# A change to a kernel

A Trainium2 kernel in Tile for eight cores. Each change is traced through the code before it is run; then its result is given, and at the end why.

## The inputs

From the reference program:

~~~python
kernel_name = 'mk_rec_standalone_d1_rec_r8_16dac0'
~~~

The reference program's inputs, by name, type and shape, before any split over the cores:

~~~text
r_keys: bfloat16 [512, 1024, 64]
r_queries: bfloat16 [512, 64]
L0_rec_W_att: bfloat16 [64, 64]
L0_rec_gru_Wx: bfloat16 [64, 192]
L0_rec_gru_Wh: bfloat16 [64, 192]
L0_rec_gru_b_in: bfloat16 [192]
L0_rec_gru_b_rec: bfloat16 [192]
L0_rec_agru_Wx: bfloat16 [64, 128]
L0_rec_agru_Wh: bfloat16 [64, 128]
L0_rec_agru_b: bfloat16 [128]
~~~

## The kernel

This version passes the check below.

~~~python
from concourse import bass, mybir
from concourse.masks import make_identity
from concourse.kernels.custom_comms.mesh import tile_mesh_allgather_device
A = mybir.AluOpType
F = mybir.ActivationFunctionType
BF = mybir.dt.bfloat16
F16 = mybir.dt.float16
F32 = mybir.dt.float32
AX = mybir.AxisListType
T = 1024
L = 76
NCH = 12
NSTEP = 188
GC = 6
SB = 4
TAIL = 28
GN = GC * 32
PAIRS = 32
TOL = 2.0 ** -7
NEVAL = 3
NSAMP = 64
NB = 4
def input_shard_spec():
    s = ("core_a", "core_b", "hbm")
    return {"r_keys": (s, None, None), "r_queries": (s, None)}
def kernel(tc, ins, outs):
    nc = tc.nc
    keys = ins["r_keys"]
    with tc.sbuf_pool(name="const", bufs=1) as cp, tc.sbuf_pool(name="gall", bufs=1) as gp:
        def bd(name, src, ngate, q):
            t = cp.tile([128, ngate, 128], BF, name=name)
            nc.vector.memset(t[:], 0.0)
            v = src[:, :].rearrange("e (g u) -> e g u", g=ngate)
            q.dma_start(out=t[0:64, :, 0:64], in_=v)
            q.dma_start(out=t[64:128, :, 64:128], in_=v)
            return t
        G = gp.tile([128, T, 32], F16, name="G")
        mm = nc.tensor.matmul
        kw = dict(skip_group_check=True)
        ET = mybir.EngineType
        sc_pool = tc.psum_pool(name="scp", bufs=1)
        sc = sc_pool.__enter__().tile([128, T], F32, name="sc")
        with (
            tc.sbuf_pool(name="xp", bufs=1) as xp,
            tc.sbuf_pool(name="stg", bufs=3) as stg,
            tc.sbuf_pool(name="wk", bufs=2) as wk,
            tc.psum_pool(name="psg", bufs=1) as psg,
        ):
            identb = cp.tile([128, 128], BF, name="identb")
            make_identity(nc, identb[:])
            WX = bd("WX", ins["L0_rec_gru_Wx"], 3, nc.scalar)
            WH = bd("WH", ins["L0_rec_gru_Wh"], 3, nc.scalar)
            def bias(name, src, ngate, q):
                t = cp.tile([128, ngate], BF, name=name)
                v = src[:].rearrange("(g u) -> u g", g=ngate)
                with nc.allow_non_contiguous_dma("a few bias values"):
                    for h in range(2):
                        q.dma_start(out=t[h * 64:(h + 1) * 64, :], in_=v)
                return t
            brow = cp.tile([128, 128], BF, name="brow")
            ones = cp.tile([128, GN], BF, name="ones")
            nc.vector.memset(brow[:], 0.0)
            nc.vector.memset(ones[:], 1.0)
            b_h = ins["L0_rec_gru_b_in"][128:192].rearrange("(o h u) -> o h u", o=1, h=1)
            nc.gpsimd.dma_start(out=brow[0:1, :].rearrange("o (h u) -> o h u", h=2), in_=b_h.broadcast_to([1, 2, 64]))
            bin_ = bias("bin", ins["L0_rec_gru_b_in"], 3, nc.scalar)
            brec = bias("brec", ins["L0_rec_gru_b_rec"], 3, nc.gpsimd)
            X = xp.tile([128, T, 32], BF, name="X")
            kmain = keys[:, 0:NCH * L, :].rearrange("(h i) (k s) e -> k h i s e", h=2, k=NCH)
            ktail = keys[:, NCH * L:T, :].rearrange("(h i) (v u) e -> v h i u e", h=2, v=4)
            sts = {}
            runs = [0] + list(range(SB, L, 2 * SB)) + [L]
            run_of = [n for n in range(len(runs) - 1) for _ in range(runs[n], runs[n + 1])]
            def early(st):
                return st[:, 0:SB].rearrange("p s h e -> p (s h e)").rearrange("p (h s e) -> p h s e", h=2, s=SB)
            def load_x(n, queues):
                lo, hi = runs[n], runs[n + 1]
                sts[n] = []
                for kg in range(NCH // 4):
                    st = stg.tile([128, 2 * SB, 2, 64], BF, name=f"st{kg}")
                    if n == 0:
                        for k4 in range(4):
                            queues[(kg * 4 + k4) % len(queues)].dma_start(
                                out=early(st)[k4 * 32:(k4 + 1) * 32], in_=kmain[kg * 4 + k4, :, :, lo:hi].rearrange("h i s e -> i h s e")
                            )
                        sts[n].append(st)
                        continue
                    for k4 in range(4):
                        for h in range(2):
                            queues[(kg * 8 + k4 * 2 + h) % len(queues)].dma_start(out=st[k4 * 32:(k4 + 1) * 32, 0:hi - lo, h, :], in_=kmain[kg * 4 + k4, h, :, lo:hi])
                    sts[n].append(st)
            def load_tail():
                sts["t"] = stg.tile([128, TAIL, 2, 64], BF, name="stt", bufs=1)
                for v in range(4):
                    for h in range(2):
                        nc.sync.dma_start(out=sts["t"][v * 32:(v + 1) * 32, :, h, :], in_=ktail[v, h])
            load_x(0, [nc.sync, nc.gpsimd])
            ident = cp.tile([128, 128], F16, name="ident")
            nc.vector.tensor_copy(out=ident[:], in_=identb[:])
            bzr = cp.tile([128, 2], F32, name="bzr")
            brh = cp.tile([128, 1], F32, name="brh")
            ab = cp.tile([128, 2], F32, name="ab")
            QW = cp.tile([128, PAIRS + 1, 64], F16, name="QW")
            a16 = cp.tile([64, T], F16, name="a16")
            om32 = cp.tile([64, T], F32, name="om32")
            sel = cp.tile([64, NB, 128], F16, name="sel")
            nc.gpsimd.tensor_copy(
                out=sel[:].rearrange("b i (h u) -> b i h u", h=2),
                in_=ident[0:64, 0:64].rearrange("b (h i) -> b i h", h=2)[:, 0:NB, :].unsqueeze(3).broadcast_to([64, NB, 2, 64]),
            )
            nc.vector.memset(QW[:], 0.0)
            warm = cp.tile([128, 1], F32, name="warm")
            nc.vector.memset(warm[:], 0.0)
            nc.scalar.activation(out=warm[:], in_=warm[:], func=F.Sigmoid)
            nc.vector.tensor_tensor(out=bzr[:], in0=bin_[:, 0:2], in1=brec[:, 0:2], op=A.add)
            nc.vector.tensor_copy(out=brh[:], in_=brec[:, 2:3])
            def late_consts():
                pt = sc[:, 384:512]
                nc.vector.tensor_copy(out=ab[:], in_=abias[:])
                mm(pt[0:64, 0:64], lhsT=wq[:, 0:64], rhs=identb[0:64, 0:64], start=True, stop=True)
                mm(pt[0:64, 64:128], lhsT=wq[:, 64:128], rhs=identb[0:64, 0:64], start=True, stop=True)
                yield
                wT = cp.tile([64, 128], BF, name="wT")
                qT = cp.tile([64, 64], BF, name="qT")
                nc.vector.tensor_copy(out=wT[:, 0:64], in_=pt[0:64, 0:64])
                nc.vector.tensor_copy(out=wT[:, 64:128], in_=pt[0:64, 0:64])
                nc.vector.tensor_copy(out=qT[:], in_=pt[0:64, 64:128])
                yield
                mm(pt[:, 0:64], lhsT=wT[:], rhs=qT[:], start=True, stop=True)
                yield
                for h in range(2):
                    dst = QW[h * 64:(h + 1) * 64].rearrange("p i b -> p (i b)")
                    nc.vector.tensor_copy(out=dst[:, h * 32:h * 32 + 65 * 31 + 1:65], in_=pt[h * 64:(h + 1) * 64, h * 32:h * 32 + 32])
                    yield
            def tx(s, kg):
                if s < SB:
                    for h in range(2):
                        mm(sc[h * 64:h * 64 + 64, s % 2 * 512 + kg * 128:s % 2 * 512 + (kg + 1) * 128], lhsT=early(sts[0][kg])[:, h, s, :], rhs=identb[:], start=True, stop=True)
                    return
                if s < L:
                    src = sts[run_of[s]][kg][:, s - runs[run_of[s]]].rearrange("p h e -> p (h e)")
                elif s < L + TAIL and kg == 0:
                    src = sts["t"][:, s - L].rearrange("p h e -> p (h e)")
                else:
                    return
                mm(sc[:, s % 2 * 512 + kg * 128:s % 2 * 512 + (kg + 1) * 128], lhsT=src, rhs=identb[:], start=True, stop=True)
            def xout(s):
                n, t0, step = (NCH, s, L) if s < L else (4, NCH * L + s - L, TAIL)
                nc.scalar.copy(out=X[:, t0:t0 + (n - 1) * step + 1:step, :], in_=sc[:, s % 2 * 512:s % 2 * 512 + n * 32].rearrange("p (k i) -> p k i", i=32))
            def feed(s):
                if s < L and s in runs and run_of[s] + 2 < len(runs) - 1:
                    load_x(run_of[s] + 2, [nc.sync])
                if s == 8:
                    load_tail()
            def cols(t, g, j):
                t0 = L * GC * g + j
                return t[:, t0:t0 + (GC - 1) * L + 1:L, :]
            def v3(t):
                return t[:].rearrange("p (k i) -> p k i", i=32)
            S = {}
            def new(pool, nm, g, j, dt=F16):
                t = pool.tile([128, GN], dt, name=f"{nm}{g}")
                S[nm, g, j] = t
                return t
            for g in range(2):
                nc.vector.memset(new(wk, "p", g, -1)[:], 0.0)
                nc.vector.memset(new(wk, "zg", g, -1)[:], 0.0)
                t = new(wk, "gi", g, -1)
                nc.vector.memset(t[:], 0.0)
                S["g", g, -1] = v3(t)
            def rx(g, j):
                t = new(psg, "pr", g, j, F32)
                mm(v3(t), lhsT=WX[:, 1, :], rhs=cols(X, g, j), start=True, stop=False, **kw)
            def zx(g, j):
                t = new(psg, "pz", g, j, F32)
                mm(v3(t), lhsT=WX[:, 0, :], rhs=cols(X, g, j), start=True, stop=False, **kw)
            def rzg(g, j):
                mm(S["pr", g, j][:], lhsT=WH[:, 1, :], rhs=S["zg", g, j - 1][:], start=False, stop=False, **kw)
            def rp(g, j):
                mm(S["pr", g, j][:], lhsT=WH[:, 1, :], rhs=S["p", g, j - 1][:], start=False, stop=True, **kw)
            def sx(g, j):
                t = S["pb", g, j] = psg.tile([128, 2, 256], F32, name=f"pb{g}")
                mm(t[:, 1, 0:GN], lhsT=brow[:], rhs=ones[:], start=True, stop=False, **kw)
                mm(t[:, 1, 0:GN].rearrange("p (k i) -> p k i", i=32), lhsT=WX[:, 2, :], rhs=cols(X, g, j), start=False, stop=False, **kw)
            def rhg(g, j):
                mm(S["pb", g, j][:, 0, 0:GN].rearrange("p (k i) -> p k i", i=32), lhsT=WH[:, 2, :], rhs=S["g", g, j - 1], start=False, stop=True, **kw)
            def zgm(g, j):
                mm(v3(S["pz", g, j]), lhsT=WH[:, 0, :], rhs=S["g", g, j - 1], start=False, stop=True, **kw)
            def gg(g, j):
                if j == 0:
                    return
                dst = S["g", g, j - 1] = cols(G, g, j - 1)
                if j == NSTEP:
                    dst = v3(S["end"][g])
                nc.vector.tensor_tensor(out=dst, in0=v3(S["zg", g, j - 1]), in1=v3(S["p", g, j - 1]), op=A.add)
            def r(g, j):
                nc.scalar.activation(out=new(wk, "r", g, j)[:], in_=S["pr", g, j][:], func=F.Sigmoid, bias=bzr[:, 1:2])
            def z(g, j):
                nc.scalar.activation(out=new(wk, "z", g, j)[:], in_=S["pz", g, j][:], func=F.Sigmoid, bias=bzr[:, 0:1])
            def m1(g, j):
                nc.vector.scalar_tensor_tensor(out=new(wk, "m", g, j)[:], in0=S["pb", g, j][:, 0, 0:GN], scalar=brh[:], in1=S["r", g, j][:], op0=A.add, op1=A.mult)
            def im(g, j):
                mm(S["pb", g, j][:, 1, 0:GN], lhsT=ident[:], rhs=S["m", g, j][:], start=False, stop=True, **kw)
            def zn(g, j):
                nc.vector.tensor_scalar(out=new(wk, "zn", g, j)[:], in0=S["z", g, j][:], scalar1=-1.0, scalar2=1.0, op0=A.mult, op1=A.add)
            def zg(g, j):
                nc.gpsimd.tensor_tensor(out=v3(new(wk, "zg", g, j)), in0=v3(S["z", g, j]), in1=S["g", g, j - 1], op=A.mult)
            def p(g, j):
                nc.vector.scalar_tensor_tensor(out=new(wk, "p", g, j)[:], in0=S["pb", g, j][:, 1, 0:GN], scalar=0.0, in1=S["zn", g, j][:], op0=A.max, op1=A.mult)
            period = [
                (p, 0, 0), (xout, 0, 0), (im, 1, 1), (zg, 1, 1), (rx, 1, 2), (zn, 1, 1), (rzg, 0, 1), (rp, 0, 1), (gg, 0, 1), (sx, 0, 1),
                (p, 1, 1), (r, 0, 1), (zgm, 0, 1), (rhg, 0, 1), (rzg, 1, 2), (z, 0, 1), (rp, 1, 2), (gg, 1, 2), (zx, 1, 2), (sx, 1, 2),
                (m1, 0, 1), (r, 1, 2), (rhg, 1, 2), (zg, 0, 1), (zgm, 1, 2), (zn, 0, 1), (zx, 0, 2), (im, 0, 1), (m1, 1, 2), (z, 1, 2),
                (tx, 0, 0), (tx, 2, 0), (rx, 0, 2), (tx, 1, 0),
            ]
            PF = 2
            dg = gp.tile([128, NCH - 1, 32], F16, name="dg")
            dd = gp.tile([128, NCH - 1, 32], F32, name="dd")
            S["end"] = [gp.tile([128, GN], F16, name=f"end{g}") for g in range(2)]
            load_x(1, [nc.sync])
            AX_ = bd("AWX", ins["L0_rec_agru_Wx"], 2, nc.sync)
            AH = bd("AWH", ins["L0_rec_agru_Wh"], 2, nc.sync)
            abias = bias("abias", ins["L0_rec_agru_b"], 2, nc.sync)
            wq = cp.tile([64, 128], BF, name="wq")
            nc.sync.dma_start(out=wq[:, 0:64], in_=ins["L0_rec_W_att"][:, :])
            nc.sync.dma_start(out=wq[:, 64:128], in_=ins["r_queries"][:, :])
            late = late_consts()
            pieces = [
                (0, 112, 1, 114), (112, 20, 6, 134), (568, 20, 6, 134), (132, 24, 5, 158), (512, 24, 6, 158), (968, 24, 1, 158),
                (156, 32, 5, NSTEP + 2), (536, 32, 6, NSTEP + 2), (992, 32, 1, NSTEP + 2),
            ]
            todo = [(i,) + pc for pc in pieces for i in range(PAIRS)]
            def logit(m):
                if todo and m >= todo[0][4]:
                    i, t0, n, nk, _ = todo.pop(0)
                    o, v = (sc[:, t0:t0 + n], G[:, t0:t0 + n, i]) if nk == 1 else (
                        sc[:, t0:t0 + nk * L].rearrange("b (k j) -> b k j", j=L)[:, :, 0:n],
                        G[:, t0:t0 + nk * L, i].rearrange("p (k j) -> p k j", j=L)[:, :, 0:n],
                    )
                    mm(o, lhsT=QW[:, i:i + 2, :].rearrange("p i b -> p (i b)"), rhs=v, start=i == 0, stop=i == PAIRS - 1, **kw)
            with tc.manual_schedule(engines={ET.PE, ET.Activation, ET.DVE, ET.Pool}):
                for s in range(PF):
                    feed(s)
                    for kg in range(3):
                        tx(s, kg)
                    if s + 1 < PF:
                        xout(s)
                for m in range(-2, NSTEP + 2):
                    s = m + 2 + PF
                    feed(s)
                    if m >= 24:
                        next(late, None)
                    for op, g, o in period:
                        j = m + o
                        if op is tx:
                            if s < L + TAIL:
                                tx(s, g)
                            logit(m)
                        elif op is xout:
                            if s - 1 < L + TAIL:
                                xout(s - 1)
                        elif 0 <= j < NSTEP or (op is gg and j == NSTEP):
                            op(g, j)
            for g in range(2):
                n = GC - g
                t0 = g * GC * L + NSTEP - 1
                nc.gpsimd.tensor_tensor(
                    out=dg[:, g * GC:g * GC + n, :], in0=v3(S["end"][g])[:, 0:n, :], in1=G[:, t0:t0 + (n - 1) * L + 1:L, :], op=A.subtract
                )
            nc.gpsimd.tensor_tensor(out=dd[:], in0=dg[:], in1=dg[:], op=A.mult)
            for g in range(2):
                nc.vector.tensor_copy(out=cols(G, g, NSTEP - 1), in_=v3(S["end"][g]))
            while todo:
                logit(NSTEP + 2)
        def gs(i, half):
            return G[:, half * 512:(half + 1) * 512, i]
        HT = cp.tile([128, PAIRS], BF, name="HT")
        with tc.tile_pool(name="dr", bufs=1, space=bass.MemoryType.DRAM) as dr:
            aD = dr.tile([2, PAIRS, T], F16, name="aD")
            oD = dr.tile([2, PAIRS, T], F32, name="oD")
            def softmax(lg):
                with tc.sbuf_pool(name="att", bufs=1) as at:
                    mx = at.tile([64, 1], F32, name="mx")
                    sm = at.tile([64, 1], F32, name="sm")
                    rs = at.tile([64, 1], F32, name="rs")
                    ex = at.tile([64, 1024], F32, name="ex")
                    nc.vector.reduce_max(out=mx[:], in_=lg[0:64, :], axis=AX.X)
                    nc.vector.tensor_scalar(out=mx[:], in0=mx[:], scalar1=-1.0, scalar2=None, op0=A.mult)
                    nc.scalar.activation(out=ex[:], in_=lg[0:64, :], func=F.Exp, bias=mx[:], accum_out=sm[:])
                    nc.vector.reciprocal(out=rs[:], in_=sm[:])
                    nc.scalar.activation(out=warm[0:64, :], in_=sm[:], func=F.Sigmoid)
                    nc.vector.tensor_scalar(out=a16[:], in0=ex[:], scalar1=rs[:], scalar2=None, op0=A.mult)
                    nc.sync.dma_start(out=aD[:, :, :].rearrange("h i t -> (h i) t"), in_=a16[:])
                    nc.vector.tensor_scalar(out=om32[:], in0=a16[:], scalar1=-1.0, scalar2=1.0, op0=A.mult, op1=A.add)
                    nc.sync.dma_start(out=oD[:, :, :].rearrange("h i t -> (h i) t"), in_=om32[:])
            softmax(sc)
            sc_pool.__exit__(None, None, None)
            mags = cp.tile([128, 4], F32, name="mags")
            nc.vector.reduce_max(out=mags[:, 0:1], in_=dd[:].rearrange("p k i -> p (k i)"), axis=AX.X)
            ge = cp.tile([128, 2], F32, name="ge")
            for g in range(2):
                nc.vector.reduce_max(out=ge[:, g:g + 1], in_=S["end"][g][:], axis=AX.X, apply_absolute_value=True)
            nc.vector.reduce_max(out=mags[:, 1:2], in_=ge[:], axis=AX.X)
            nc.vector.tensor_tensor(out=mags[:, 1:2], in0=mags[:, 1:2], in1=mags[:, 1:2], op=A.mult)
            acc = cp.tile([128, NSAMP], F32, name="acc")
            def fixed_point(neval):
                nc.vector.memset(acc[:], 0.0)
                with (
                    tc.sbuf_pool(name="ab", bufs=2) as pa_,
                    tc.sbuf_pool(name="kk", bufs=1) as kp,
                    tc.sbuf_pool(name="tmp", bufs=3) as tp,
                    tc.psum_pool(name="aps2", bufs=1) as ps,
                ):
                    K = [[kp.tile([128, T + 1], F16, name=f"k{l}_{n}") for n in range(4)] for l in range(NB)]
                    for l in range(NB):
                        for n in range(4):
                            nc.vector.memset(K[l][n][:, 0:1], 0.0)
                    al, om = {}, {}
                    def load_a(i):
                        al[i] = pa_.tile([128, T], F16, name=f"al{i % NB}")
                        om[i] = pa_.tile([128, T], F32, name=f"om{i % NB}")
                        if i < NB:
                            return
                        for h in range(2):
                            hp = slice(h * 64, h * 64 + 64)
                            nc.sync.dma_start(out=al[i][hp], in_=aD[h, i:i + 1, :].broadcast_to([64, T]))
                            nc.sync.dma_start(out=om[i][hp], in_=oD[h, i:i + 1, :].broadcast_to([64, T]))
                    blocks, per = PAIRS // NB, NB * neval
                    keyed = [(-1.0 + l / NB, l, 0) for l in range(NB)]
                    for blk in range(blocks - 2):
                        for e in range(per):
                            keyed.append((blk * per + e, blk * NB + e % NB, 1 + e // NB))
                        for l in range(NB):
                            keyed.append((blk * per + 2.5 * (l + 1) + 0.25, (blk + 1) * NB + l, 0))
                    seq = [(i, ev) for _, i, ev in sorted(keyed)]
                    a0, b0 = PAIRS - 2 * NB, PAIRS - NB
                    seq += [u for l in range(NB) for u in ((a0 + l, 1), (b0 + l, 0))]
                    for ev in range(1, neval):
                        seq += [u for l in range(NB) for u in ((b0 + l, ev), (a0 + l, ev + 1))]
                    seq += [(b0 + l, neval) for l in range(NB)]
                    U = [{} for _ in seq]
                    halves = [slice(0, 512), slice(512, 1024)]
                    def kbuf(i, ev):
                        return K[i % NB][(i // NB % 2) * 2 + ev % 2]
                    def s_spread(n):
                        t = ps.tile([128, T], F32, name="pC" if n % 2 else "pR")
                        for hs in halves:
                            mm(t[:, hs], lhsT=sel[:, n, :], rhs=a16[:, hs], start=True, stop=True)
                        nc.scalar.copy(out=al[n][:], in_=t[:])
                        nc.scalar.activation(out=om[n][:], in_=t[:], func=F.Copy, scale=-1.0, bias=1.0)
                    def s_load(n):
                        i, ev = seq[n]
                        if ev == 1 and i + NB < PAIRS:
                            load_a(i + NB)
                    def s_R(n):
                        i, ev = seq[n]
                        if ev:
                            t = U[n]["R"] = ps.tile([128, T], F32, name="pR")
                            for half, hs in enumerate(halves):
                                mm(t[:, hs], lhsT=AX_[:, 0, :], rhs=gs(i, half), start=True, stop=False)
                            for hs in halves:
                                mm(t[:, hs], lhsT=AH[:, 0, :], rhs=kbuf(i, ev - 1)[:, hs], start=False, stop=True)
                    def s_C(n):
                        i, ev = seq[n]
                        if ev:
                            t = U[n]["C"] = ps.tile([128, T], F32, name="pC")
                            for hs in halves:
                                mm(t[:, hs], lhsT=AH[:, 1, :], rhs=kbuf(i, ev - 1)[:, hs], start=True, stop=True)
                    def s_rc(n):
                        if seq[n][1]:
                            t = U[n]["rc"] = tp.tile([128, T], F16, name="rc", bufs=2)
                            nc.scalar.copy(out=t[:], in_=U[n]["C"][:])
                    def s_r(n):
                        if seq[n][1]:
                            t = U[n]["r"] = tp.tile([128, T], F16, name="ar", bufs=2)
                            nc.scalar.activation(out=t[:], in_=U[n]["R"][:], func=F.Sigmoid, bias=ab[:, 0:1])
                    def s_m(n):
                        if seq[n][1]:
                            t = U[n]["m"] = tp.tile([128, T], F16, name="am", bufs=2)
                            nc.vector.tensor_tensor(out=t[:], in0=U[n]["rc"][:], in1=U[n]["r"][:], op=A.mult)
                    def s_X(n):
                        i, ev = seq[n]
                        t = U[n]["S"] = ps.tile([128, T], F32, name="pS", bufs=2)
                        for half, hs in enumerate(halves):
                            mm(t[:, hs], lhsT=AX_[:, 1, :], rhs=gs(i, half), start=True, stop=ev == 0)
                        if ev:
                            for hs in halves:
                                mm(t[:, hs], lhsT=ident[:], rhs=U[n]["m"][:, hs], start=False, stop=True)
                    def s_c(n):
                        t = U[n]["c"] = tp.tile([128, T], F16, name="ac")
                        nc.scalar.activation(out=t[:], in_=U[n]["S"][:], func=F.Relu, bias=ab[:, 1:2])
                    def s_p(n):
                        t = U[n]["p"] = tp.tile([128, T], F16, name="apc")
                        nc.gpsimd.tensor_tensor(out=t[:], in0=U[n]["c"][:], in1=al[seq[n][0]][:], op=A.mult)
                    def s_scan(n):
                        i, ev = seq[n]
                        nc.vector.tensor_tensor_scan(
                            out=kbuf(i, ev)[:, 1:T + 1], data0=om[i][:], data1=U[n]["p"][:], initial=0.0, op0=A.mult, op1=A.add
                        )
                        U[n] = {}
                    def s_out(n):
                        i, ev = seq[n]
                        if ev == neval:
                            kn, ko = kbuf(i, ev), kbuf(i, ev - 1)
                            nc.gpsimd.tensor_copy(out=HT[:, i:i + 1], in_=kn[:, T:T + 1])
                            d = tp.tile([128, NSAMP], F16, name="d")
                            sl = slice(T // NSAMP, T + 1, T // NSAMP)
                            nc.gpsimd.tensor_tensor(out=d[:], in0=kn[:, sl], in1=ko[:, sl], op=A.subtract)
                            t = U[n]["dd"] = tp.tile([128, NSAMP], F32, name="dd")
                            nc.gpsimd.tensor_tensor(out=t[:], in0=d[:], in1=d[:], op=A.mult)
                    def s_watch(n):
                        if seq[n][1] == neval:
                            nc.vector.tensor_tensor(out=acc[:], in0=acc[:], in1=U[n]["dd"][:], op=A.max)
                    stages = [
                        (s_load, 0), (s_R, 0), (s_rc, 0), (s_m, 1), (s_scan, 3), (s_C, -1), (s_c, 2), (s_r, 0),
                        (s_X, 1), (s_p, 2), (s_out, 4), (s_watch, 5),
                    ]
                    for l in range(NB):
                        load_a(l)
                    with tc.manual_schedule(engines={ET.PE, ET.Activation, ET.DVE, ET.Pool}):
                        for n in range(-2, NB):
                            if n >= 0:
                                s_spread(n)
                                s_p(n)
                                s_scan(n)
                            if n + 2 < NB:
                                s_X(n + 2)
                                s_c(n + 2)
                        for n in range(NB - 1, len(seq) + 5):
                            for st, lag in stages:
                                if NB <= n - lag < len(seq):
                                    st(n - lag)
            fixed_point(NEVAL)
            flag = cp.tile([1, 1], mybir.dt.int32, name="flag")
            def judge():
                with tc.psum_pool(name="chp", bufs=1) as chp, tc.sbuf_pool(name="chs", bufs=1) as chs:
                    nc.vector.reduce_max(out=mags[:, 2:3], in_=acc[:], axis=AX.X)
                    nc.vector.reduce_max(out=mags[:, 3:4], in_=HT[:], axis=AX.X, apply_absolute_value=True)
                    nc.vector.tensor_tensor(out=mags[:, 3:4], in0=mags[:, 3:4], in1=mags[:, 3:4], op=A.mult)
                    m16 = chs.tile([128, 4], BF, name="m16")
                    nc.vector.tensor_copy(out=m16[:], in_=mags[:])
                    pm = chp.tile([1, 4, 128], F32, name="pm")
                    for q in range(4):
                        mm(pm[:, q, :], lhsT=m16[:, q:q + 1], rhs=identb[:], start=True, stop=True)
                    mg = chs.tile([1, 4], F32, name="mg")
                    nc.vector.reduce_max(out=mg[:], in_=pm[:], axis=AX.X)
                    ok = chs.tile([1, 2], F32, name="ok")
                    nc.vector.scalar_tensor_tensor(out=ok[:], in0=mg[:, 1:4:2], scalar=TOL * TOL, in1=mg[:, 0:3:2], op0=A.mult, op1=A.is_ge)
                    nc.vector.tensor_scalar(out=ok[:], in0=ok[:], scalar1=-1.0, scalar2=1.0, op0=A.mult, op1=A.add)
                    nc.vector.scalar_tensor_tensor(out=flag[:], in0=ok[:, 0:1], scalar=2.0, in1=ok[:, 1:2], op0=A.mult, op1=A.add)
                return nc.values_load(flag[0:1, 0:1], min_val=0, max_val=3)
            with tc.If(judge() >= 1):
                fixed_point(2 * NEVAL)
                with tc.If(judge() >= 1):
                    UF = 8
                    with tc.sbuf_pool(name="fs", bufs=1) as fs, tc.psum_pool(name="fp", bufs=1) as fp:
                        gst = fs.tile([128, 32], F16, name="gst")
                        nc.vector.memset(gst[:], 0.0)
                        with tc.For_i(0, T, UF) as t0:
                            st = fs.tile([64, UF, 64], BF, name="fst")
                            nc.sync.dma_start(out=st[:], in_=keys[:, bass.ds(t0, UF), :])
                            px = fp.tile([128, UF, 32], F32, name="px")
                            for u in range(UF):
                                for h in range(2):
                                    hb = slice(h * 32, h * 32 + 32)
                                    mm(px[h * 64:(h + 1) * 64, u, :], lhsT=st[hb, u, :], rhs=identb[hb, hb], start=True, stop=True)
                            xs = fs.tile([128, UF, 32], BF, name="fx")
                            nc.vector.tensor_copy(out=xs[:], in_=px[:])
                            gb = fs.tile([128, UF, 32], F16, name="gb")
                            for u in range(UF):
                                gp_ = gst[:] if u == 0 else gb[:, u - 1, :]
                                pg = [fp.tile([128, 32], F32, name=f"pg{q}") for q in range(4)]
                                mm(pg[3][:], lhsT=brow[:], rhs=ones[:, 0:32], start=True, stop=False)
                                for q, wx, wh in ((0, 0, 0), (1, 1, 1), (2, None, 2), (3, 2, None)):
                                    if wx is not None:
                                        mm(pg[q][:], lhsT=WX[:, wx, :], rhs=xs[:, u, :], start=q < 2, stop=False)
                                    if wh is not None:
                                        mm(pg[q][:], lhsT=WH[:, wh, :], rhs=gp_, start=wx is None, stop=True)
                                z, r, m, zn, zg, p = [fs.tile([128, 32], F16, name=f"f{nm}") for nm in ("z", "r", "m", "zn", "zg", "p")]
                                nc.scalar.activation(out=z[:], in_=pg[0][:], func=F.Sigmoid, bias=bzr[:, 0:1])
                                nc.scalar.activation(out=r[:], in_=pg[1][:], func=F.Sigmoid, bias=bzr[:, 1:2])
                                nc.vector.scalar_tensor_tensor(out=m[:], in0=pg[2][:], scalar=brh[:], in1=r[:], op0=A.add, op1=A.mult)
                                mm(pg[3][:], lhsT=ident[:], rhs=m[:], start=False, stop=True)
                                nc.vector.tensor_scalar(out=zn[:], in0=z[:], scalar1=-1.0, scalar2=1.0, op0=A.mult, op1=A.add)
                                nc.vector.tensor_tensor(out=zg[:], in0=z[:], in1=gp_, op=A.mult)
                                nc.vector.scalar_tensor_tensor(out=p[:], in0=pg[3][:], scalar=0.0, in1=zn[:], op0=A.max, op1=A.mult)
                                nc.vector.tensor_tensor(out=gb[:, u, :], in0=zg[:], in1=p[:], op=A.add)
                            nc.vector.tensor_copy(out=gst[:], in_=gb[:, UF - 1, :])
                            nc.vector.tensor_copy(out=G[:, bass.ds(t0, UF), :], in_=gb[:])
                    with tc.psum_pool(name="aps", bufs=1) as aps:
                        lg = aps.tile([128, T], F32, name="lg")
                        for half in range(2):
                            for i in range(PAIRS):
                                mm(lg[:, half * 512:(half + 1) * 512], lhsT=QW[:, i:i + 2, :].rearrange("p i b -> p (i b)"), rhs=gs(i, half), start=i == 0, stop=i == PAIRS - 1)
                        softmax(lg)
                    with tc.sbuf_pool(name="fs2", bufs=1) as fs, tc.psum_pool(name="fp2", bufs=1) as fp:
                        hst = fs.tile([128, 32], F16, name="hst")
                        nc.vector.memset(hst[:], 0.0)
                        with tc.For_i(0, T, UF) as t0:
                            a8 = fs.tile([128, 32, UF], F16, name="a8")
                            o8 = fs.tile([128, 32, UF], F32, name="o8")
                            for h in range(2):
                                hp = slice(h * 64, h * 64 + 64)
                                with nc.allow_non_contiguous_dma("a few steps of each row"):
                                    nc.sync.dma_start(out=a8[hp], in_=aD[h:h + 1, :, bass.ds(t0, UF)].broadcast_to([64, 32, UF]))
                                    nc.sync.dma_start(out=o8[hp], in_=oD[h:h + 1, :, bass.ds(t0, UF)].broadcast_to([64, 32, UF]))
                            gb = fs.tile([128, UF, 32], F16, name="gb2")
                            nc.vector.tensor_copy(out=gb[:], in_=G[:, bass.ds(t0, UF), :])
                            for u in range(UF):
                                pr, pc, pq = [fp.tile([128, 32], F32, name=f"h{q}") for q in range(3)]
                                mm(pr[:], lhsT=AX_[:, 0, :], rhs=gb[:, u, :], start=True, stop=False)
                                mm(pr[:], lhsT=AH[:, 0, :], rhs=hst[:], start=False, stop=True)
                                mm(pc[:], lhsT=AH[:, 1, :], rhs=hst[:], start=True, stop=True)
                                mm(pq[:], lhsT=AX_[:, 1, :], rhs=gb[:, u, :], start=True, stop=False)
                                r, m, c, ac, oh = [fs.tile([128, 32], F16, name=f"g{nm}") for nm in ("r", "m", "c", "a", "o")]
                                nc.scalar.activation(out=r[:], in_=pr[:], func=F.Sigmoid, bias=ab[:, 0:1])
                                nc.vector.tensor_tensor(out=m[:], in0=pc[:], in1=r[:], op=A.mult)
                                mm(pq[:], lhsT=ident[:], rhs=m[:], start=False, stop=True)
                                nc.scalar.activation(out=c[:], in_=pq[:], func=F.Relu, bias=ab[:, 1:2])
                                nc.vector.tensor_tensor(out=ac[:], in0=c[:], in1=a8[:, :, u], op=A.mult)
                                nc.vector.tensor_tensor(out=oh[:], in0=hst[:], in1=o8[:, :, u], op=A.mult)
                                nc.vector.tensor_tensor(out=hst[:], in0=oh[:], in1=ac[:], op=A.add)
                        nc.vector.tensor_copy(out=HT[:], in_=hst[:])
        with tc.sbuf_pool(name="op", bufs=1) as op, tc.psum_pool(name="ops", bufs=1) as ops:
            every = op.tile([128, 8, PAIRS], BF, name="every")
            tile_mesh_allgather_device(tc, every[:], HT[:], "R p f -> S p R f", replica_groups=[list(range(8))])
            res = op.tile([128, 2, 128], BF, name="res")
            for R in range(2):
                po = ops.tile([128, 128], BF, name=f"po{R}")
                nc.tensor.transpose(po[:], every[:, R * 4:R * 4 + 4, :], identb[:])
                nc.vector.tensor_copy(out=res[:, R, :], in_=po[:])
                ov = outs[0][:, :].rearrange("(R r h i) u -> R r i h u", R=2, r=4, h=2)
                for r4 in range(4):
                    (nc.sync if r4 % 2 else nc.scalar).dma_start(out=ov[R, r4], in_=res[r4 * 32:(r4 + 1) * 32, R, :].rearrange("p (h u) -> p h u", h=2))
~~~

## The check

Each version is built for the chip and then run in the instruction-level simulator with its race detector on. The run must end, and the outputs must be finite and agree with the reference within bounds. A version can fail by a data race, a semaphore race, a deadlock, NaN or inf, wrong values, a read of memory that it has not written, or a refusal by the build. The simulator fills memory that was never written with NaN and refuses most reads of bytes that still belong to an earlier tile. Tile gives a tile its slot at its first write; tiles of one tag take their slots in the order in which the code first writes them, while other ready work may be reordered; a deadlock over slots is found when the kernel is built.

## Change 1, to the kernel above

~~~diff
--- before.py
+++ after.py
@@ -190,8 +190,6 @@
                 if j == 0:
                     return
                 dst = S["g", g, j - 1] = cols(G, g, j - 1)
-                if j == NSTEP:
-                    dst = v3(S["end"][g])
                 nc.vector.tensor_tensor(out=dst, in0=v3(S["zg", g, j - 1]), in1=v3(S["p", g, j - 1]), op=A.add)
             def r(g, j):
                 nc.scalar.activation(out=new(wk, "r", g, j)[:], in_=S["pr", g, j][:], func=F.Sigmoid, bias=bzr[:, 1:2])
@@ -216,7 +214,10 @@
             PF = 2
             dg = gp.tile([128, NCH - 1, 32], F16, name="dg")
             dd = gp.tile([128, NCH - 1, 32], F32, name="dd")
-            S["end"] = [gp.tile([128, GN], F16, name=f"end{g}") for g in range(2)]
+            met = gp.tile([128, NCH - 1, 32], F16, name="met")
+            def joint(g):
+                n, t0 = GC - g, g * GC * L + NSTEP - 1
+                return slice(g * GC, g * GC + n), G[:, t0:t0 + (n - 1) * L + 1:L, :]
             load_x(1, [nc.sync])
             AX_ = bd("AWX", ins["L0_rec_agru_Wx"], 2, nc.sync)
             AH = bd("AWH", ins["L0_rec_agru_Wh"], 2, nc.sync)
@@ -250,6 +251,9 @@
                     feed(s)
                     if m >= 24:
                         next(late, None)
+                    if m in (120, 124):
+                        ks_, v = joint((m - 120) // 4)
+                        nc.gpsimd.tensor_copy(out=met[:, ks_, :], in_=v)
                     for op, g, o in period:
                         j = m + o
                         if op is tx:
@@ -262,14 +266,9 @@
                         elif 0 <= j < NSTEP or (op is gg and j == NSTEP):
                             op(g, j)
             for g in range(2):
-                n = GC - g
-                t0 = g * GC * L + NSTEP - 1
-                nc.gpsimd.tensor_tensor(
-                    out=dg[:, g * GC:g * GC + n, :], in0=v3(S["end"][g])[:, 0:n, :], in1=G[:, t0:t0 + (n - 1) * L + 1:L, :], op=A.subtract
-                )
+                ks_, v = joint(g)
+                nc.gpsimd.tensor_tensor(out=dg[:, ks_, :], in0=v, in1=met[:, ks_, :], op=A.subtract)
             nc.gpsimd.tensor_tensor(out=dd[:], in0=dg[:], in1=dg[:], op=A.mult)
-            for g in range(2):
-                nc.vector.tensor_copy(out=cols(G, g, NSTEP - 1), in_=v3(S["end"][g]))
             while todo:
                 logit(NSTEP + 2)
         def gs(i, half):
@@ -297,12 +296,9 @@
             sc_pool.__exit__(None, None, None)
             mags = cp.tile([128, 4], F32, name="mags")
             nc.vector.reduce_max(out=mags[:, 0:1], in_=dd[:].rearrange("p k i -> p (k i)"), axis=AX.X)
-            ge = cp.tile([128, 2], F32, name="ge")
-            for g in range(2):
-                nc.vector.reduce_max(out=ge[:, g:g + 1], in_=S["end"][g][:], axis=AX.X, apply_absolute_value=True)
-            nc.vector.reduce_max(out=mags[:, 1:2], in_=ge[:], axis=AX.X)
+            nc.vector.reduce_max(out=mags[:, 1:2], in_=met[:].rearrange("p k i -> p (k i)"), axis=AX.X, apply_absolute_value=True)
             nc.vector.tensor_tensor(out=mags[:, 1:2], in0=mags[:, 1:2], in1=mags[:, 1:2], op=A.mult)
-            acc = cp.tile([128, NSAMP], F32, name="acc")
+            acc = cp.tile([128, NB, NSAMP], F16, name="acc")
             def fixed_point(neval):
                 nc.vector.memset(acc[:], 0.0)
                 with (
@@ -338,7 +334,7 @@
                     for ev in range(1, neval):
                         seq += [u for l in range(NB) for u in ((b0 + l, ev), (a0 + l, ev + 1))]
                     seq += [(b0 + l, neval) for l in range(NB)]
-                    U = [{} for _ in seq]
+                    U, far = [{} for _ in seq], {}
                     halves = [slice(0, 512), slice(512, 1024)]
                     def kbuf(i, ev):
                         return K[i % NB][(i // NB % 2) * 2 + ev % 2]
@@ -406,11 +402,12 @@
                             d = tp.tile([128, NSAMP], F16, name="d")
                             sl = slice(T // NSAMP, T + 1, T // NSAMP)
                             nc.gpsimd.tensor_tensor(out=d[:], in0=kn[:, sl], in1=ko[:, sl], op=A.subtract)
-                            t = U[n]["dd"] = tp.tile([128, NSAMP], F32, name="dd")
-                            nc.gpsimd.tensor_tensor(out=t[:], in0=d[:], in1=d[:], op=A.mult)
+                            if i % NB == 0:
+                                far[i // NB] = tp.tile([128, NB, NSAMP], F16, name="dd", bufs=2)
+                            nc.gpsimd.tensor_tensor(out=far[i // NB][:, i % NB, :], in0=d[:], in1=d[:], op=A.mult)
                     def s_watch(n):
-                        if seq[n][1] == neval:
-                            nc.vector.tensor_tensor(out=acc[:], in0=acc[:], in1=U[n]["dd"][:], op=A.max)
+                        if seq[n][1] == neval and seq[n][0] % NB == NB - 1:
+                            nc.vector.tensor_tensor(out=acc[:], in0=acc[:], in1=far[seq[n][0] // NB][:], op=A.max)
                     stages = [
                         (s_load, 0), (s_R, 0), (s_rc, 0), (s_m, 1), (s_scan, 3), (s_C, -1), (s_c, 2), (s_r, 0),
                         (s_X, 1), (s_p, 2), (s_out, 4), (s_watch, 5),
@@ -434,7 +431,7 @@
             flag = cp.tile([1, 1], mybir.dt.int32, name="flag")
             def judge():
                 with tc.psum_pool(name="chp", bufs=1) as chp, tc.sbuf_pool(name="chs", bufs=1) as chs:
-                    nc.vector.reduce_max(out=mags[:, 2:3], in_=acc[:], axis=AX.X)
+                    nc.vector.reduce_max(out=mags[:, 2:3], in_=acc[:].rearrange("p l t -> p (l t)"), axis=AX.X)
                     nc.vector.reduce_max(out=mags[:, 3:4], in_=HT[:], axis=AX.X, apply_absolute_value=True)
                     nc.vector.tensor_tensor(out=mags[:, 3:4], in0=mags[:, 3:4], in1=mags[:, 3:4], op=A.mult)
                     m16 = chs.tile([128, 4], BF, name="m16")
~~~

### Trace

1. Hunks in order.
- `gg`: the branch that sent j == NSTEP into `S["end"][g]` goes, so step 187 lands in G.
- `S["end"]` goes. `met` [128, 11, 32] F16 is added to `gp`, with helper `joint(g)`.
- Main loop: Pool `tensor_copy` into `met` at m = 120 and 124.
- Tail: `dg` becomes G minus `met`; the two DVE copies end -> G go.
- `mags[:, 1:2]` is reduced from `met`; `ge` goes. `acc` becomes [128, 4, 64] F16.
- `fixed_point`: dict `far`; tag "dd" becomes [128, 4, 64] F16, bufs=2, one tile per block; `s_watch` runs once per block.
- `judge`: `acc` is flattened before its reduce.

2. Indices of `joint`. For g = 0, n = 6 and t0 = 187, so the times are 187, 263, ..., 567 and the slice is 0:6. For g = 1, n = 5 and t0 = 456 + 187 = 643, so the times are 643, ..., 947 and the slice is 6:11. The end expressions are 187 + 381 = 568 and 643 + 305 = 948, below T = 1024. Together the slices fill all 11 rows of `met` and `dg`.

3. Does G hold the right values at m = 120? Chunk c at step j writes time 76c + j. Time 187 + 76k is therefore written by chunk k+2 at j = 35 where that chunk exists, by chunk k+1 at j = 111, and by chunk k at j = 187. `gg(g, j)` writes step j-1. Its offset is 1 for group 0, so step 111 is written at m = 111; its offset is 2 for group 1, so step 111 is written at m = 110. Time 567 is chunk 6, in group 1, at 456 + 111. All eleven bytes rows are written before the copy is traced at m = 120 or 124.

4. Could the copy be overtaken by the final write? Group 0 writes step 187 with `gg(0, 188)` at m = 187, and group 1 with `gg(1, 188)` at m = 186. Nothing else touches those times between. The copy is an ordinary traced instruction, so Tile records RAW on DVE's writes and WAR against the later `gg`. Its order on Pool is a program order in which everything it needs is already issued, so no cycle arises.

5. Does the direct write of step 187 disturb a reader? Logit pieces that reach step 187 are (156, 32, 5), ending at 187 and its repeats, (536, 32, 6), ending at 567 and repeats, and (992, 32, 1), ending at 1023. Their threshold is NSTEP + 2 = 190, while the loop's last m is 189. They run in `while todo` after the loop. The earlier pieces stop at 155 + 76k or equivalent, one below the next piece's start. `S["g", g, 187]` is not read by any step, since `zg`, `rhg` and `zgm` run only for j < 188. So the removed copies leave no reader without a writer: `gg(g, 188)` writes all six columns of each group itself, and the tail `dg` reads follow it by a tracked dependency.

6. Operand legality. The new Pool copy is SBUF to SBUF, F16, 128 partitions from dim 0, with later dims inside the row. `dg` subtract is the same form. No PSUM is involved. The Trainium skill's GPSIMD page warns that consecutive Pool instructions are no barrier across Q7 cores; here each core reads only its own partitions of `met`, and the consumer on DVE waits on a semaphore.

7. Does the changed magnitude matter? `met` is the step-111 estimate of the junctions, where before all step-187 states were used. `judge` tests mags1 * 2^-14 >= mags0. The two estimates differ by the very quantity tested, so for a converged recurrence the maximum is close, apart from times (chunk 11's end and non-junction columns were never in both). If the test turned pessimistic, the fallback recomputes everything into G and HT. No path to wrong output appears from a smaller magnitude; a larger one would need unconverged junctions.

8. Order inside `fixed_point`. blocks = 8, per = 12. In blocks 0 to 5, keys blk*12 + e with e = 8..11 give ev = 3 for l = 0, 1, 2, 3 in that order. Block 6 (a0 = 24) gets ev 3 in the ev = 2 trip, l ascending between b0's entries. Block 7 (b0 = 28) ends the list, l ascending. So `i % NB == 0` creates `far[i // NB]` before any other l writes it.

9. Is `far` complete when `s_watch` reads? For l = 3 at position n, `s_out` is called at n + 4 and `s_watch` at n + 5. Slices l = 0, 1, 2 were written earlier, so all four 64-wide rows exist. The final position len-1 gives n = len + 4, the loop's last value. `s_scan` resets `U[n] = {}` at lag 3, but `far` is separate and survives.

10. Slots: could bufs=2 deadlock? far[0] is read once, by the watch after its l = 3. far[2] needs that slot at the first `s_out` of block 2, twelve-odd positions after block 1's. Even at the tail, block 7's tile needs block 5's slot, whose watch was traced long before. Manual order on Pool and DVE has the releasing watch ahead, so the slot wait is met.

11. F16 range. `d` is already F16 and its square is now rounded to F16. Squares overflow only for |d| above about 255, far outside a converging attention GRU. Squares under about 2^-25 may go to zero, which only makes the test pass. With a state near 1 the threshold is 2^-14, well representable; for small states the test is coarser. That affects the flag, and can change an output only where three evaluations were insufficient, which the working fallback decision cannot be shown to depend on from these lines. `setup_float32`'s draws are not printed.

12. `acc`: memset covers [128, 4, 64]; the max has equal shapes and dtypes; in-place overlap is exact. "p l t -> p (l t)" is contiguous, and the reduce is a max, not an accumulating add, into F32 `mags`.

13. Space: `met` 704 bytes replaces 768 of ends; `acc` grows 256 bytes, "dd" from 768 to 1024. Growth is small against a rough 192 KB peak in `fixed_point`, about 20 KB below the limit.

14. Names: `ks_` and `v` at outer level meet no closure that reads an outer `v`; `logit` binds its own. No use of `S["end"]` or `ge` remains in the printed lines.

15. Weighing: the riskiest access is the `met` copy, closed by `gg` having written step 111 at m = 110 and 111, and the overwrite at m = 186 and 187 being tracked. The remaining doubt is the coarser F16 convergence measure. The forecast is a pass.

Verdict before the run: it passes the check (chance of passing: 88 in 100).

### Result

The version passed the check.

## Why change 1 passed

A near version read memory that it had not written, or went out of bounds:

~~~text
concourse.bass_interp.WorkerFailure: Worker process crashed during simulation: 1 (exit code 1), 2 (exit code 1), 3 (exit code 1), 4 (exit code 1), 5 (exit code 1), 6 (exit code 1), 7 (exit code 1), 8 (exit code 1)
Worker 1 raised RuntimeError: Attempt to read data for sbuf tensor dd_13490 (id: 2991) accessed memory that's potentially conflicting with
- dd_12814 (line 406, id: 2842)
(The other workers' errors are in this exception's `raised`, and on stderr.)
~~~

From that version to this one:

~~~diff
--- before.py
+++ after.py
@@ -404,9 +404,9 @@
                             nc.gpsimd.tensor_tensor(out=d[:], in0=kn[:, sl], in1=ko[:, sl], op=A.subtract)
                             if i % NB == 0:
-                                far["t"] = tp.tile([128, NB, NSAMP], F16, name="dd", bufs=2)
-                            nc.gpsimd.tensor_tensor(out=far["t"][:, i % NB, :], in0=d[:], in1=d[:], op=A.mult)
+                                far[i // NB] = tp.tile([128, NB, NSAMP], F16, name="dd", bufs=2)
+                            nc.gpsimd.tensor_tensor(out=far[i // NB][:, i % NB, :], in0=d[:], in1=d[:], op=A.mult)
                     def s_watch(n):
                         if seq[n][1] == neval and seq[n][0] % NB == NB - 1:
-                            nc.vector.tensor_tensor(out=acc[:], in0=acc[:], in1=far["t"][:], op=A.max)
+                            nc.vector.tensor_tensor(out=acc[:], in0=acc[:], in1=far[seq[n][0] // NB][:], op=A.max)
                     stages = [
                         (s_load, 0), (s_R, 0), (s_rc, 0), (s_m, 1), (s_scan, 3), (s_C, -1), (s_c, 2), (s_r, 0),
~~~

The weak place is the change from a tile kept per position, `U[n]["dd"]`, to one tile shared by a block. At the tail, the list puts `(a0 + 3, 3)` directly before `(b0, 3)`: units 27 and 28, blocks 6 and 7. `s_out` has lag 4, `s_watch` lag 5, and `stages` lists `s_out` first. In the trip where unit 27 is watched, unit 28's `s_out` is therefore issued first and creates block 7's tile.

With the near version's single key `far["t"]`, that rebinds the name before the watch. The watch then reads all four rows of a tile whose row 0 alone is written. The message shows a read of `dd_13490` meeting `dd_12814`; likely these are block 7's tile and block 5's, the earlier owner of that slot under `bufs=2`. Block 6's maximum would also be missed.

Here `far[seq[n][0] // NB]` looks up 27 // 4 = 6, so the watch reads block 6's four written rows while block 7's tile fills the other slot. For blocks 0 to 4 the next block's first ev 3 comes 12 positions after the block's last one, and for block 5 it comes 18 after, so one key would serve there. The rule comes from the code's stage order and Python binding; the refusal is the checker's stated rule for bytes of an earlier tile.

On a chip. No chip run of this version is shown, and a pass in the simulator leaves that open.

The trace in hindsight. The forecast was right. Steps 8 to 10 decided it: rows filled in order of l, a dictionary outside `U`, two slots. Step 9 showed that unit l = 3's block is full but did not place `s_out` of position p + 1 ahead of `s_watch` of position p, the one spot where the key matters; the near run shows that spot. Step 10 is false in "twelve-odd positions after block 1's": twelve evaluations and four ev 0 entries make 16. Its slot conclusion stands, since block 7's first ev 3 comes 25 positions after block 5's last. The pass settles the doubts of steps 7 and 11 over the changed magnitude and F16 squares for these inputs only.

To carry over. When per-item tiles in a lagged stage list become one tile per group, find where the last item of one group adjoins the first of the next, and check which tile the later-listed reader's name then denotes.
